# A change to a kernel

A Trainium2 kernel in Tile for eight cores. Each change is traced through the code before it is run; then its result is given, and at the end why.

## The inputs

From the reference program:

~~~python
kernel_name = 'mk_vit_tower_d1_tok_img2048_r4_ff6c5d'
~~~

The reference program's inputs, by name, type and shape, before any split over the cores:

~~~text
x: bfloat16 [16, 192, 64, 2]
L0_tok_log_dt: bfloat16 [192]
L0_tok_B_ri: bfloat16 [192, 64, 2]
L0_tok_inv_A_real: bfloat16 [192, 64]
L0_tok_A_imag: bfloat16 [192, 64]
L0_attn_Wq: bfloat16 [512, 512]
L0_attn_Wk: bfloat16 [512, 512]
L0_attn_Wv: bfloat16 [512, 1024]
L0_attn_Wg: bfloat16 [512, 1024]
L0_attn_Wo: bfloat16 [1024, 512]
L0_attn_g_norm_weight: bfloat16 [128]
L0_ffn_W_gate: bfloat16 [16, 512]
L0_ffn_W_qkv: bfloat16 [1536, 512]
~~~

## The kernel

This version passes the check below.

~~~python
import numpy as np
import ml_dtypes
import concourse.bass as bass
import concourse.tile as tile
from concourse import mybir
from concourse.libnrt import PhysicalAddress, get_dma_mask_from_physical, logical_to_physical_core_id
F32 = mybir.dt.float32
BF = mybir.dt.bfloat16
ALU = mybir.AluOpType
ACTF = mybir.ActivationFunctionType
AX = mybir.AxisListType
NCORES = 8
TL = 24
T = 192
HID = 512
GROUPS = [list(range(8))]
MAGIC = 12582912.0
TWO_PI = 6.283185
INV_2PI = float(1.0 / (2.0 * np.pi))
ORDER = [int(c) for c in "0000000001121212121200120211112121221222221"]
SQA = (0, 1)
LMIN, LMAX = 1.0e-20, 1.0e30
LJ = (1.0, 0.0, 128.0, 256.0, 384.0)
KSCALE = float(1.0 / np.sqrt(32.0))
def input_shard_spec():
    ax = ("core_a", "core_b", "hbm")
    return {
        "x": (None, ax, None, None),
        "L0_tok_log_dt": (ax,),
        "L0_ffn_W_qkv": (ax, None),
        "L0_tok_B_ri": (ax, None, None),
        "L0_tok_inv_A_real": (ax, None),
        "L0_tok_A_imag": (ax, None),
    }
def _bf(a):
    return np.ascontiguousarray(a.astype(ml_dtypes.bfloat16))
def _consts():
    p = np.arange(128)
    c = {}
    c["ident"] = np.eye(128, dtype=np.float32)
    c["nident"] = -np.eye(128, dtype=np.float32)
    swap = np.zeros((128, 128), np.float32)
    for m in range(128):
        swap[(m // 64) * 64 + ((m % 64) + 32) % 64, m] = 1.0
    c["swap"] = swap
    c["ones512"] = np.full((128, 128), 1.0 / 512, np.float32)
    c["m0"] = (p[None, :] >= p[:, None]).astype(np.float32)
    c["m2"] = c["m0"] * (p[None, :] // 64 == p[:, None] // 64)
    c["ones128"] = np.full((128, 128), 1.0 / 128, np.float32)
    sb = np.zeros((128, 16), np.float32)
    for h in range(32):
        sb[h, h % 16] = 128.0
    c["selb"] = sb
    c["iota"] = np.tile(np.arange(16, dtype=np.float32)[None], (128, 1))
    names = ["ident", "nident", "ones512", "swap", "m0", "m2", "ones128", "selb", "iota"]
    offs, o = {}, 0
    for n in names:
        offs[n] = (o, c[n].shape[1])
        o += c[n].shape[1]
    cst = _bf(np.concatenate([c[n] for n in names], 1))
    bm = np.zeros((96, 5 * TL + TL * 128), np.float32)
    for g in range(3):
        for t in range(TL):
            for j, l in enumerate(LJ):
                bm[g * 32 + t, j * TL + t] = l
            bm[g * 32 + t, 5 * TL + t * 128:5 * TL + (t + 1) * 128] = np.arange(128)
    bm[24] = 1.0
    bmat = _bf(bm)
    li = np.zeros((128, 5, 64), np.float32)
    li[24, 3] = 0.25
    lhs0 = _bf(li.reshape(128, 320))
    d = np.arange(64)
    inv_freq = 1.0 / 10000.0 ** (np.arange(0, 64, 2) / 64.0)
    t = np.arange(T)
    fr = t[None, :] * inv_freq[d % 32][:, None]
    cos, sin = np.cos(fr), np.sin(fr) * np.where(d < 32, -1.0, 1.0)[:, None]
    rt = np.zeros((128, 4, 4, T), np.float64)
    for h in range(8):
        l2 = np.log2(1.0 - 2.0 ** (-5.0 - h))
        gq = 2.0 ** (l2 * t) / 8.0
        gk = 2.0 ** (-l2 * t)
        r = slice((h % 2) * 64, (h % 2) * 64 + 64)
        rt[r, 0, h // 2] = cos * gq
        rt[r, 1, h // 2] = sin * gq
        rt[r, 2, h // 2] = cos * gk
        rt[r, 3, h // 2] = sin * gk
    rope = _bf(rt.reshape(128, 4 * 4 * T).astype(np.float32))
    return cst, offs, bmat, rope, lhs0
def kernel(tc, ins, outs):
    nc = tc.nc
    out = outs[0]
    V, S, G, PE = nc.vector, nc.scalar, nc.gpsimd, nc.tensor
    cst_np, offs, bmat_np, rope_np, lhs0_np = _consts()
    cst_d = nc.inline_tensor(cst_np, name="k_cst")
    bmat_d = nc.inline_tensor(bmat_np, name="k_bmat")
    rope_d = nc.inline_tensor(rope_np, name="k_rope")
    lhs0_d = nc.inline_tensor(lhs0_np, name="k_lhs0")
    ic_np = np.zeros((128, 2), np.float32)
    ic_np[64:, 0] = 1.0
    ic_np[:64, 1] = 1.0
    ic_d = nc.inline_tensor(ic_np, name="k_ic")
    from contextlib import ExitStack
    with ExitStack() as es:
        cp = es.enter_context(tc.tile_pool(name="cp", bufs=1))
        es2 = ExitStack()
        sp_ = es2.enter_context(tc.tile_pool(name="ssm", bufs=1))
        pools = {"ps": es2.enter_context(tc.tile_pool(name="ps", bufs=8, space=bass.MemoryType.PSUM))}
        def bank(dt=F32):
            return pools["ps"].tile([128, 512 if dt == F32 else 1024], dt, name="bk" if dt == F32 else "bkb", tag="bk")
        def pair():
            return bank()[:, 0:384].rearrange("p (j t) -> p j t", j=2)
        warm = sp_.tile([128, 512], BF, name="warm")
        V.memset(warm[:], 0.0)
        wps = bank()
        for i in range(11):
            PE.matmul(out=wps[:], lhsT=warm[:, 0:128], rhs=warm[:], start=True, stop=True)
        S.preload_act_table_set("natural_log_exp_and_others")
        ldt = sp_.tile([TL, 1], BF, name="ldt")
        nc.sync.dma_start(out=ldt[:], in_=ins["L0_tok_log_dt"][:].rearrange("(t o) -> t o", o=1))
        prm = sp_.tile([TL, 2, 64], BF, name="prm")
        nc.sync.dma_start(out=prm[:, 1, :], in_=ins["L0_tok_inv_A_real"][:, :])
        nc.sync.dma_start(out=prm[:, 0, :], in_=ins["L0_tok_A_imag"][:, :])
        NB = 5 * TL + TL * 128
        bmat = sp_.tile([128, NB], BF, name="bmat")
        V.memset(bmat[96:128, :], 0.0)
        nc.sync.dma_start(out=bmat[0:96, 0:1144], in_=bmat_d[:, 0:1144])
        lhs = sp_.tile([128, 320], BF, name="lhs")
        nc.sync.dma_start(out=lhs[:], in_=lhs0_d[:, :])
        nc.sync.dma_start(out=bmat[0:96, 1144:], in_=bmat_d[:, 1144:])
        cst = cp.tile([128, cst_np.shape[1]], BF, name="cst")
        nc.sync.dma_start(out=cst[:, 0:384], in_=cst_d[:, 0:384])
        bri = sp_.tile([TL, 64, 2], BF, name="bri")
        nc.gpsimd.dma_start(out=bri[:], in_=ins["L0_tok_B_ri"][:, :, :])
        ic = sp_.tile([128, 2], F32, name="ic")
        nc.gpsimd.dma_start(out=ic[:], in_=ic_d[:, :])
        cx = sp_.tile([128, 3, 128], BF, name="cx")
        xf = ins["x"][:, :, :, :].rearrange("c t n r -> (c t) (n r)")
        nc.sync.dma_start(out=cx[:], in_=xf.rearrange("(k p) f -> p k f", p=128))
        eps = cp.tile([128, 1], F32, name="eps")
        G.memset(eps[:], 1e-5)
        def cc(name, rows=128):
            o, n = offs[name]
            return cst[0:rows, o:o + n]
        rope = cp.tile([128, 4, 4, T], BF, name="rope")
        wq = cp.tile([128, 4, 512], BF, name="wq")
        wkk = cp.tile([128, 4, 512], BF, name="wkk")
        wv = cp.tile([128, 4, 1024], BF, name="wv")
        wg = cp.tile([128, 4, 1024], BF, name="wg")
        wo = cp.tile([128, 8, 512], BF, name="wo")
        gt = [cp.tile([128, 8, 512], BF, name=f"gath{i}") for i in range(3)]
        wfT = cp.tile([128, 24, 4, 64], BF, name="wfT")
        wfq = cp.tile([128, 4, 512], BF, name="wfq")
        wsend = cp.tile([128, 832], BF, name="wsend")
        wgT = wsend[:, 768:832].rearrange("p (a c) -> p a c", a=4)
        gnw = cp.tile([128, 1], BF, name="gnw")
        def ld(t, n):
            nc.sync.dma_start(out=t[:], in_=ins[n][:, :].rearrange("(k p) f -> p k f", p=128))
        ld(wq, "L0_attn_Wq")
        ld(wkk, "L0_attn_Wk")
        wf0 = sp_.tile([128, 512], BF, name="wf0")
        nc.sync.dma_start(out=wf0[:], in_=ins["L0_ffn_W_qkv"][0:128, :])
        wf1 = sp_.tile([64, 512], BF, name="wf1")
        nc.sync.dma_start(out=wf1[:], in_=ins["L0_ffn_W_qkv"][128:192, :])
        wgate = sp_.tile([16, 512], BF, name="wgate")
        nc.sync.dma_start(out=wgate[:], in_=ins["L0_ffn_W_gate"][:, :])
        nc.sync.dma_start(out=cst[:, 384:], in_=cst_d[:, 384:])
        nc.sync.dma_start(out=rope[:], in_=rope_d[:, :].rearrange("p (w m t) -> p w m t", w=4, m=4))
        ld(wg, "L0_attn_Wg")
        ld(wv, "L0_attn_Wv")
        nc.sync.dma_start(out=gnw[:], in_=ins["L0_attn_g_norm_weight"][:].rearrange("(p o) -> p o", o=1))
        ident = cc("ident")
        recvn = [cp.tile([128, 8, 4 * TL], BF, name=f"recvn{b}") for b in range(2)]
        recvh = [cp.tile([128, 8, 4 * TL], BF, name=f"recvh{b}") for b in range(2)]
        es4 = ExitStack()
        col0 = es4.enter_context(tc.collective(replica_groups=GROUPS, shared_outs=[x[:] for x in recvn + recvh] + [wfT[:]], sems=5))
        def transpose_w():
            tp = bank(BF)
            o = tp[:, 0:768].rearrange("p (j a c) -> p j a c", j=3, a=4)
            for a in range(4):
                sl = slice(a * 128, (a + 1) * 128)
                PE.transpose(out=o[:, 0:2, a], in_=wf0[:, sl], identity=ident)
                PE.transpose(out=o[:, 2, a], in_=wf1[:, sl], identity=ident[0:64, 0:64])
                PE.transpose(out=tp[:, 768 + a * 16:768 + (a + 1) * 16], in_=wgate[:, sl], identity=ident[0:16, 0:16])
            return tp
        def actset(n):
            S.preload_act_table_set(n)
        dt = sp_.tile([TL, 1], F32, name="dt")
        S.activation(out=dt[:], in_=ldt[:], func=ACTF.Exp)
        ea = sp_.tile([TL, 64], F32, name="ea")
        S.activation(out=ea[:], in_=prm[:, 1, :], func=ACTF.Exp)
        src = sp_.tile([TL, 2, 64], F32, name="src")
        V.tensor_scalar(out=src[:, 0, :], in0=ea[:], scalar1=dt[:], scalar2=-1.0, op0=ALU.mult, op1=ALU.mult)
        u0 = sp_.tile([TL, 64], F32, name="u0")
        V.tensor_scalar(out=u0[:], in0=prm[:, 0, :], scalar1=dt[:], scalar2=INV_2PI, op0=ALU.mult, op1=ALU.mult)
        ur = sp_.tile([TL, 64], F32, name="ur")
        V.tensor_scalar(out=ur[:], in0=u0[:], scalar1=MAGIC, scalar2=-MAGIC, op0=ALU.add, op1=ALU.add)
        V.tensor_tensor(out=src[:, 1, :], in0=u0[:], in1=ur[:], op=ALU.subtract)
        def put(r, s3, eng):
            l5 = lhs[r:r + TL, :].rearrange("p (s n) -> p s n", n=64)
            if eng is V:
                V.tensor_copy(out=l5[:, 2:5], in_=s3[:, 1, :].unsqueeze(1).broadcast_to([TL, 3, 64]))
            else:
                S.activation(out=l5[:, 0:2], in_=s3[:, 0, :].unsqueeze(1).broadcast_to([TL, 2, 64]), func=ACTF.Copy)
        hi = sp_.tile([TL, 2, 64], BF, name="hi")
        V.tensor_copy(out=hi[:], in_=src[:])
        r1 = sp_.tile([TL, 2, 64], F32, name="r1")
        V.tensor_tensor(out=r1[:], in0=src[:], in1=hi[:], op=ALU.subtract)
        mid = sp_.tile([TL, 2, 64], BF, name="mid")
        V.tensor_copy(out=mid[:], in_=r1[:])
        lo = sp_.tile([TL, 2, 64], BF, name="lo")
        V.tensor_tensor(out=lo[:], in0=r1[:], in1=mid[:], op=ALU.subtract)
        for r, t_ in ((0, hi), (32, mid), (64, lo)):
            put(r, t_, S)
            put(r, t_, V)
        lhr, lhu, lhv = lhs[:, 0:128], lhs[:, 128:256], lhs[:, 192:320]
        def gm(a, b_, nm, op=ALU.mult):
            o = sp_.tile([TL, 64], F32, name=nm)
            G.tensor_tensor(out=o[:], in0=a, in1=b_, op=op)
            return o
        Ai, Br, Bi = prm[:, 0, :], bri[:, :, 0], bri[:, :, 1]
        a2s = gm(Ai, Ai, "a2s")
        e2s = gm(ea[:], ea[:], "e2s")
        den = gm(e2s[:], a2s[:], "den", ALU.add)
        rden = sp_.tile([TL, 64], F32, name="rden")
        rcp = V.reciprocal(out=rden[:], in_=den[:])
        x1 = gm(Bi, Ai, "x1")
        x2 = gm(Br, ea[:], "x2")
        n1 = gm(x1[:], x2[:], "n1", ALU.subtract)
        x3 = gm(Br, Ai, "x3")
        x4 = gm(Bi, ea[:], "x4")
        n2 = gm(x3[:], x4[:], "n2", ALU.add)
        nrden = sp_.tile([TL, 64], F32, name="nrden")
        G.tensor_scalar(out=nrden[:], in0=rden[:], scalar1=-1.0, scalar2=1.0, op0=ALU.mult, op1=ALU.mult)
        strip = sp_.tile([TL, 7, 64], F32, name="strip")
        G.tensor_tensor(out=strip[:, 1, :], in0=n1[:], in1=rden[:], op=ALU.mult)
        for blks, n_, rd in (((2, 6), n2, rden), ((0, 4), n2, nrden), ((3, 5), n1, nrden)):
            for k in blks:
                G.tensor_tensor(out=strip[:, k, :], in0=n_[:], in1=rd[:], op=ALU.mult)
        sthi = sp_.tile([TL, 7, 64], BF, name="sthi")
        G.tensor_copy(out=sthi[:], in_=strip[:])
        stlo = sp_.tile([TL, 7, 64], BF, name="stlo")
        G.tensor_tensor(out=stlo[:], in0=strip[:], in1=sthi[:], op=ALU.subtract)
        NS = 5 * TL
        spt = bank()
        for x, lw in enumerate((lhu, lhv)):
            PE.matmul(out=spt[:, x * NS:(x + 1) * NS], lhsT=lw, rhs=bmat[:, 0:NS], start=True, stop=True)
        rsm = sp_.tile([128, 2 * NS], BF, name="rsm")
        V.tensor_scalar(out=rsm[:], in0=spt[:, 0:2 * NS], scalar1=MAGIC, scalar2=-MAGIC, op0=ALU.add, op1=ALU.add)
        for x, lw in enumerate((lhu, lhv)):
            PE.matmul(out=spt[:, x * NS:(x + 1) * NS], lhsT=lw, rhs=bmat[:, 0:NS], start=True, stop=False)
            PE.matmul(out=spt[:, x * NS:(x + 1) * NS], lhsT=cc("nident"), rhs=rsm[:, x * NS:(x + 1) * NS], start=False, stop=True)
        spr = bank()
        PE.matmul(out=spr[:, 0:NS], lhsT=lhr, rhs=bmat[:, 0:NS], start=True, stop=True)
        Ds = sp_.tile([128, NS], F32, name="Ds")
        S.activation(out=Ds[:], in_=spr[:, 0:NS], func=ACTF.Exp)
        NCH, CT = 6, 4
        D = sp_.tile([128, TL * 128], BF, name="D")
        E2 = sp_.tile([128, TL, 128], BF, name="E2")
        vps = []
        lastD = None
        Cs = sp_.tile([128, 2, 16, TL], BF, name="Cs")
        tbl = sp_.tile([128, 2, 4, TL], F32, name="tbl")
        def c_tables():
            cps = bank(BF)[:, 0:768].rearrange("p (w x) -> p w x", w=2)
            for w in range(2):
                for k in range(3):
                    lw = cx[:, k, :].rearrange("p (n r) -> p r n", r=2)[:, w, :]
                    for s2 in range(2):
                        PE.transpose(out=cps[s2 * 64:(s2 + 1) * 64, w, k * 128:(k + 1) * 128], in_=lw, identity=ident)
            return cps
        def c_copy(w):
            o = Cs[:, w, :, :].rearrange("p (b d) t -> p d b t", b=2)
            return S.activation(out=o, in_=cps[:, w].rearrange("p (d b t) -> p d b t", d=8, b=2), func=ACTF.Copy)
        def rp_(ch):
            c0 = NS + ch * 512
            rp = bank()
            PE.matmul(out=rp[:], lhsT=lhr, rhs=bmat[:, c0:c0 + 512], start=True, stop=True)
            return S.activation(out=D[:, ch * 512:(ch + 1) * 512], in_=rp[:], func=ACTF.Exp)
        def vp_(ch):
            vp = bank()
            c0 = NS + ch * 512
            PE.matmul(out=vp[:], lhsT=lhu, rhs=bmat[:, c0:c0 + 512], start=True, stop=True)
            rb = sp_.tile([128, 512], BF, name="rb", bufs=3)
            with tc.issue_after(rcp.ins):
                V.tensor_scalar(out=rb[:], in0=vp[:], scalar1=MAGIC, scalar2=-MAGIC, op0=ALU.add, op1=ALU.add)
            vps.append((vp, rb))
        def sub_(ch):
            vp, rb = vps[ch]
            c0 = NS + ch * 512
            PE.matmul(out=vp[:], lhsT=lhu, rhs=bmat[:, c0:c0 + 512], start=True, stop=False)
            PE.matmul(out=vp[:], lhsT=cc("nident"), rhs=rb[:], start=False, stop=True)
        for ch in range(NCH):
            vp_(ch)
            lastD = rp_(ch)
            if ch >= 2:
                sub_(ch - 2)
        sub_(NCH - 2)
        sub_(NCH - 1)
        tp8 = bank()
        for k, st in enumerate((0, 1, 5, 4, 5, 4, 2, 3)):
            for part in (sthi, stlo):
                PE.matmul(out=tp8[:, k * TL:(k + 1) * TL], lhsT=part[:, st:st + 2, :].rearrange("p s n -> p (s n)"), rhs=ident[0:TL, 0:TL], start=(part is sthi), stop=(part is stlo))
        cps = c_tables()
        wtp = transpose_w()
        with tc.issue_after(lastD.ins):
            actset("silu_and_others")
            ss = sp_.tile([128, 2, 5, TL], F32, name="ss")
            S.activation(out=ss[:].rearrange("p x j t -> p (x j t)"), in_=spt[:, 0:2 * NS], func=ACTF.Sin, scale=TWO_PI)
            X = sp_.tile([128, 2, 5, TL], F32, name="X")
            V.tensor_tensor(out=X[:], in0=ss[:], in1=Ds[:].rearrange("p (j t) -> p j t", j=5).unsqueeze(1).broadcast_to([128, 2, 5, TL]), op=ALU.mult)
            Xp = sp_.tile([128, 2, TL], F32, name="Xp")
            V.tensor_tensor(out=Xp[:], in0=X[:, :, 0, :], in1=ic[:].unsqueeze(2).broadcast_to([128, 2, TL]), op=ALU.subtract)
            V.tensor_scalar(out=tbl[:].rearrange("p x k t -> p (x k t)"), in0=tp8[:, 0:8 * TL], scalar1=2.0, scalar2=None, op0=ALU.mult)
            pr = sp_.tile([128, 2, 4, TL], F32, name="pr")
            V.tensor_tensor(out=pr[:], in0=tbl[:], in1=Xp[:].unsqueeze(2).broadcast_to([128, 2, 4, TL]), op=ALU.mult)
            cf = sp_.tile([128, 4, TL], F32, name="cf")
            V.tensor_tensor(out=cf[:], in0=pr[:, 0], in1=pr[:, 1], op=ALU.add)
            y1 = sp_.tile([128, 2, 4, TL], F32, name="y1")
            V.tensor_tensor(out=y1[:], in0=X[:, 0, 1:5, :].unsqueeze(1).broadcast_to([128, 2, 4, TL]), in1=cf[:, 0:2].unsqueeze(2).broadcast_to([128, 2, 4, TL]), op=ALU.mult)
            y2 = sp_.tile([128, 2, 4, TL], F32, name="y2")
            V.tensor_tensor(out=y2[:], in0=X[:, 1, 1:5, :].unsqueeze(1).broadcast_to([128, 2, 4, TL]), in1=cf[:, 2:4].unsqueeze(2).broadcast_to([128, 2, 4, TL]), op=ALU.mult)
            YW = sp_.tile([128, 2, 4, TL], BF, name="YW")
            V.tensor_tensor(out=YW[:], in0=y1[:], in1=y2[:], op=ALU.add)
            LCH = 3
            lt = TL // LCH
            tsl = [slice(ch * lt, (ch + 1) * lt) for ch in range(LCH)]
            P12 = [[sp_.tile([128, 4, 16, lt], BF, name=f"P{ch}{w}") for w in range(2)] for ch in range(LCH)]
            def coef(ch):
                for w in range(2):
                    lastC = V.tensor_tensor(out=P12[ch][w][:], in0=Cs[:, w, :, tsl[ch]].unsqueeze(1).broadcast_to([128, 4, 16, lt]), in1=YW[:, w, :, tsl[ch]].unsqueeze(2).broadcast_to([128, 4, 16, lt]), op=ALU.mult)
                return lastC
            sns = []
            def sine(ch):
                sn = sp_.tile([128, 512], BF, name="sn", bufs=6)
                sns.append(sn)
                r = S.activation(out=sn[:], in_=vps[ch][0][:], func=ACTF.Sin, scale=TWO_PI)
                for _ in range(1 if ch < 1 else 0):
                    PE.matmul(out=spt[:], lhsT=warm[:, 0:128], rhs=sn[:], start=True, stop=True)
                return r
            def e2_(ch, eng):
                return eng.tensor_tensor(out=E2[:, ch * CT:(ch + 1) * CT, :].rearrange("p t b -> p (t b)"), in0=sns[ch][:], in1=D[:, ch * 512:(ch + 1) * 512], op=ALU.mult)
            sine(0)
            sine(1)
            for ch in range(2, NCH):
                lastS = sine(ch)
            with tc.issue_after(lastS.ins):
                c_copy(0)
                lastS = c_copy(1)
            for ch in (0, 1, 2, 5):
                lastP = e2_(ch, G)
            coef(0)
            e2_(3, V)
            lastC = coef(1)
            with tc.issue_after(lastC.ins):
                e2_(4, V)
            coef(2)
        sh = cp.tile([128, 16, 4, TL], BF, name="sh")
        sn_ = cp.tile([128, 16, 4, TL], BF, name="snrm")
        with tc.issue_after(lastS.ins):
            actset("natural_log_exp_and_others")
            kpss = []
            for ch in range(LCH):
                kps = bank()
                kpss.append(kps)
                for tt in range(lt):
                    for w in range(2):
                        PE.matmul(out=kps[:, tt * 64:(tt + 1) * 64], lhsT=E2[:, ch * lt + tt, :], rhs=P12[ch][w][:, :, :, tt].rearrange("p a c -> p (a c)"), start=(w == 0), stop=(w == 1))
                S.activation(out=sh[:, :, :, tsl[ch]].rearrange("p c a t -> p t a c"), in_=kps[:].rearrange("p (t a c) -> p t a c", t=lt, a=4), func=ACTF.Copy)
            hcs, vss = [], []
            def center(ch):
                ts = tsl[ch]
                mp = bank()
                for a in range(4):
                    r = PE.matmul(out=mp[:, 0:128], lhsT=cc("ones512"), rhs=sh[:, :, a, ts], start=(a == 0), stop=(a == 3))
                hc = sp_.tile([128, 16, 4, lt], BF, name="hc", bufs=3)
                V.tensor_tensor(out=hc[:], in0=sh[:, :, :, ts], in1=mp[:, 0:128].rearrange("p (c t) -> p c t", c=16).unsqueeze(2).broadcast_to([128, 16, 4, lt]), op=ALU.subtract)
                hcs.append(hc)
                if ch:
                    return r
                if ch == 0:
                    PE.matmul(out=kpss[0][:], lhsT=warm[:, 0:128], rhs=hc[:].rearrange("p c a t -> p (c a t)"), start=True, stop=True)
            def square(ch):
                hc = hcs[ch]
                sq = sp_.tile([128, 16, 4, lt], BF, name="sq", bufs=3)
                if ch in SQA:
                    S.activation(out=sq[:], in_=hc[:], func=ACTF.Square)
                else:
                    V.tensor_tensor(out=sq[:], in0=hc[:], in1=hc[:], op=ALU.mult)
                vp = bank()
                for a in range(4):
                    PE.matmul(out=vp[:, 0:128], lhsT=cc("ones512"), rhs=sq[:, :, a, :], start=(a == 0), stop=(a == 3))
                vss.append(vp)
            for ch in range(LCH):
                lastM = center(ch)
            with tc.issue_after(lastM.ins):
                for ch in range(LCH):
                    square(ch)
            lnvs, lastL = [None] * LCH, lastS
            def lnvar(ch):
                lnvs[ch] = sp_.tile([128, 128], F32, name="lnv", bufs=3)
                return S.activation(out=lnvs[ch][:], in_=vss[ch][:, 0:128], func=ACTF.Ln, bias=eps[:])
            def norm(ch):
                rstd = sp_.tile([128, 16, lt], BF, name="rstd", bufs=3)
                r = S.activation(out=rstd[:].rearrange("p c t -> p (c t)"), in_=lnvs[ch][:], func=ACTF.Exp, scale=-0.5)
                V.tensor_tensor(out=sn_[:, :, :, tsl[ch]], in0=hcs[ch][:], in1=rstd[:].unsqueeze(2).broadcast_to([128, 16, 4, lt]), op=ALU.mult)
                for _ in range(2 if ch < 2 else 5):
                    PE.matmul(out=kpss[0][:], lhsT=warm[:, 0:128], rhs=sn_[:, :, :, tsl[ch]].rearrange("p c a t -> p (c a) t"), start=True, stop=True)
                return r
            for f, ch in ((lnvar, 0), (lnvar, 1), (norm, 0), (norm, 1), (lnvar, 2), (norm, 2)):
                with tc.issue_after(lastL.ins):
                    lastL = f(ch)
        with tc.issue_after(lastL.ins):
            actset("silu_and_others")
            S.activation(out=wsend[:], in_=wtp[:, 0:832], func=ACTF.Copy)
        xs = [(recvn[0], sn_, 0), (recvn[1], sn_, 1), (recvh[0], sh, 0), (recvh[1], sh, 1)]
        for (dst, sr, b), sem in zip(xs, col0.sems):
            col0.remote_dma_broadcast_einops(dst[:], sr[:, b * 8:(b + 1) * 8].rearrange("p d a t -> p d (a t)"), remote_sem=sem, rearrange="R p S f -> S p R f")
        col0.remote_dma_broadcast_einops(wfT[:].rearrange("p (r j) a c -> p r (j a c)", j=3), wsend[:, 0:768], remote_sem=col0.sems[4], repeat="R p f -> S p R f")
        col0.wait_inc(col0.sems[4], 16, acquire=[wfT[:]])
        for (dst, sr, b), sem in zip(xs, col0.sems):
            col0.wait_inc(sem, 16, acquire=[dst[:]])
        es4.close()
        es2.close()
        wks = [es.enter_context(tc.tile_pool(name=f"wk{u}", bufs=1, reuse_waits="tile")) for u in range(3)]
        pss = [es.enter_context(tc.tile_pool(name=f"ps{u}", bufs=(3, 3, 2)[u], space=bass.MemoryType.PSUM, reuse_waits="tile")) for u in range(3)]
        ksz = [cp.tile([128, 4, 128], BF, name=f"ksz{u}") for u in range(3)]
        vsa = [cp.tile([128, 33], BF, name=f"vsa{u}") for u in range(3)]
        p2f = cp.tile([128, 4224], BF, name="p2f")
        p2x = p2f[:].rearrange("p (b x) -> p b x", x=2112)[:, :, 0:2048].rearrange("p b (h z q) -> p h b z q", z=2, q=64)[:, :, :, 0, :]
        p2m = [p2f[:, b * 2048:(b + 1) * 2048].rearrange("p (h q) -> p h q", q=128) for b in range(2)]
        with tc.issue_after(lastP.ins):
            for u in range(3):
                G.memset(ksz[u][:], 0.0)
                G.memset(vsa[u][:, 32:33], 1.0)
            G.memset(p2f[:], 0.0)
        zgs = [cp.tile([128, 8, 128], BF, name=f"zg{u}") for u in range(3)]
        hns = [cp.tile([128, 4, 128], BF, name=f"hn{u}") for u in range(3)]
        hrs = [cp.tile([128, 4, 128], BF, name=f"hr{u}") for u in range(3)]
        def load_h(eng, dst, src, b):
            v = src[b][:].rearrange("p r (a t) -> p a r t", a=4)
            m, t = dst[b], dst[2][:, :, b * 64:(b + 1) * 64]
            eng.tensor_copy(out=m[:, :, 0:120].rearrange("p a (r t) -> p a r t", r=5), in_=v[:, :, 0:5, :])
            eng.tensor_copy(out=m[:, :, 120:128], in_=v[:, :, 5, 0:8])
            eng.tensor_copy(out=t[:, :, 0:16], in_=v[:, :, 5, 8:24])
            return eng.tensor_copy(out=t[:, :, 16:64].rearrange("p a (r t) -> p a r t", r=2), in_=v[:, :, 6:8, :])
        def bk4():
            return bank()[:].rearrange("p (m t) -> p m t", m=4)
        def proj(dst, w, col0, rhs, evac):
            for mq in range(dst.shape[1] // 4):
                pt = bk4()
                for j in range(4):
                    c = col0 + (mq * 4 + j) * 128
                    for a in range(4):
                        PE.matmul(out=pt[:, j], lhsT=w[:, a, c:c + 128], rhs=rhs[:, a, :], start=(a == 0), stop=(a == 3))
                r = evac(dst[:, mq * 4:mq * 4 + 4, :], pt)
            return r
        def acopy(o, i):
            return S.activation(out=o, in_=i, func=ACTF.Copy)
        def gate(u):
            return proj(zgs[u], wg, 0, hns[u], lambda o, i: S.activation(out=o, in_=i, func=ACTF.Silu))
        def rot(u, x, w, m=slice(0, 4)):
            if u < 2:
                return x, rope[:, w, :, 0:128]
            return x.rearrange("p m (b t) -> p m b t", b=2), rope[:, w, :, 128:192].unsqueeze(2).broadcast_to([128, 4, 2, 64])
        def qk(u):
            wk = wks[u]
            roped = []
            for wi, wt in ((0, wq), (2, wkk)):
                qb = wk.tile([128, 4, 128], BF, name="qb", tag="t15", bufs=3)
                r1 = wk.tile([128, 4, 128], BF, name="r1", tag="t15", bufs=3)
                r2 = wk.tile([128, 4, 128], BF, name="r2", tag="t15", bufs=3)
                proj(qb, wt, 0, hns[u], acopy)
                pt = bk4()
                for m in range(4):
                    PE.matmul(out=pt[:, m], lhsT=cc("swap"), rhs=qb[:, m, :], start=True, stop=True)
                x, tb = rot(u, qb[:], wi)
                (V if u == 0 else G).tensor_tensor(out=rot(u, r1[:], wi)[0], in0=x, in1=tb, op=ALU.mult)
                x, tb = rot(u, pt, wi + 1)
                V.tensor_tensor(out=rot(u, r2[:], wi)[0], in0=x, in1=tb, op=ALU.mult)
                ro = cp.tile([128, 4, 128], BF, name=f"ro{wi}_{u}")
                V.tensor_tensor(out=ro[:], in0=r1[:], in1=r2[:], op=ALU.add)
                roped.append(ro)
            return roped
        qks, vss_ = [None] * 3, [None] * 3
        safe = cp.tile([128, 4], BF, name="safe")
        flags = cp.tile([128, 2, 48], BF, name="flags")
        rcs = cp.tile([128, 3, 2, 8], F32, name="rcs")
        safes = cp.tile([128, 8, 4], BF, name="safes")
        again, lasts = [], []
        guard = (cp.tile([128, 128], F32, name="kq"), cp.tile([128, 128], F32, name="qk_"), cp.tile([128, 16], F32, name="nm"),
                 cp.tile([128, 4], F32, name="xm"), cp.tile([128, 4, 128], F32, name="sc"), cp.tile([128, 2, 16], BF, name="nh"),
                 cp.tile([32, 16, 128], BF, name="nT"))
        def true_max(u, p0, fq, mask):
            kq, qk_, nm, xm, sc, nh, nT = guard
            BIG = 1.0e30
            V.tensor_scalar(out=kq[:], in0=mask, scalar1=BIG, scalar2=-BIG, op0=ALU.mult, op1=ALU.add)
            tp = bank(BF)
            PE.transpose(out=tp[:, 0:128], in_=mask, identity=ident)
            V.tensor_scalar(out=qk_[:], in0=tp[:, 0:128], scalar1=BIG, scalar2=-BIG, op0=ALU.mult, op1=ALU.add)
            for m in range(4):
                pt = bk4()
                PE.matmul(out=pt, lhsT=fq[:, m, :], rhs=ksz[u][:], start=True, stop=True)
                V.tensor_tensor(out=sc[:], in0=pt, in1=qk_[:].unsqueeze(1).broadcast_to([128, 4, 128]), op=ALU.add)
                V.tensor_reduce(out=nm[:, m * 4:m * 4 + 4], in_=sc[:], axis=AX.X, op=ALU.max)
                if u == 2:
                    pt = bk4()
                    for b in range(2):
                        r = slice(b * 64, b * 64 + 64)
                        PE.matmul(out=pt[r], lhsT=fq[:, m, r], rhs=ksz[b][:], start=True, stop=True)
                    V.tensor_reduce(out=xm[:], in_=pt, axis=AX.X, op=ALU.max)
                    V.tensor_tensor(out=nm[:, m * 4:m * 4 + 4], in0=nm[:, m * 4:m * 4 + 4], in1=xm[:], op=ALU.max)
            V.tensor_scalar(out=nh[:, 0], in0=nm[:], scalar1=-1.0, scalar2=None, op0=ALU.mult)
            V.tensor_tensor(out=nm[:], in0=nm[:], in1=nh[:, 0], op=ALU.add)
            V.tensor_scalar(out=nh[:, 1], in0=nm[:], scalar1=-1.0, scalar2=None, op0=ALU.mult)
            tp = bank(BF)
            PE.transpose(out=tp[0:32, 0:128], in_=nh[:].rearrange("p i h -> p (i h)"), identity=ident)
            V.tensor_tensor(out=nT[:], in0=tp[0:32, 0:128].unsqueeze(1).broadcast_to([32, 16, 128]), in1=cc("selb", 32).unsqueeze(2).broadcast_to([32, 16, 128]), op=ALU.mult)
            def less_max(g):
                o = bank()[:]
                PE.matmul(out=o, lhsT=cc("ones128", 32), rhs=nT[:, g::4, :], start=True, stop=False)
                return o
            for g in range(4):
                if u == 2:
                    pt = less_max(g).rearrange("p (m b t) -> p m b t", m=4, b=2)
                    for b in range(2):
                        PE.matmul(out=pt[:, :, b], lhsT=ksz[b][:, g, :], rhs=fq[:, :, b * 64:b * 64 + 64], start=False, stop=(b == 1))
                    S.activation(out=p2x[:, g::4], in_=pt, func=ACTF.Exp)
                pt = less_max(g).rearrange("p (m q) -> p m q", m=4)
                PE.matmul(out=pt, lhsT=ksz[u][:, g, :], rhs=fq[:], start=False, stop=True)
                V.tensor_tensor(out=sc[:], in0=pt, in1=kq[:].unsqueeze(1).broadcast_to([128, 4, 128]), op=ALU.add)
                S.activation(out=p0[:, g::4, :], in_=sc[:], func=ACTF.Exp)
        def unit(u):
            wk, hn, zg = wks[u], hns[u], zgs[u]
            mask = cc("m0" if u < 2 else "m2")
            mask4 = mask.unsqueeze(1).broadcast_to([128, 4, 128])
            qks[u] = qr, kr = qk(u)
            p0 = wk.tile([128, 16, 128], BF, name="p0")
            if u == 2:
                G.memset(p0[:], 0.0)
            yield
            v = cp.tile([128, 1024], BF, name=f"v{u}")
            vss_[u] = v
            for n in range(2):
                vp = bank()
                for a in range(4):
                    PE.matmul(out=vp[:], lhsT=hn[:, a, :], rhs=wv[:, a, n * 512:(n + 1) * 512], start=(a == 0), stop=(a == 3))
                acopy(v[:, n * 512:(n + 1) * 512], vp[:])
            yield
            s0 = wk.tile([128, 2, 4, 128], BF, name="s0", tag="tA")
            s2 = wk.tile([128, 2, 4, 2, 64], BF, name="s2", tag="s2") if u == 2 else None
            for e in range(2):
                r = slice(e * 64, e * 64 + 64)
                pt = bk4()
                for m in range(4):
                    PE.matmul(out=pt[:, m], lhsT=kr[r, m, :], rhs=qr[r, m, :], start=True, stop=True)
                V.tensor_tensor(out=s0[:, e], in0=pt, in1=mask4, op=ALU.mult)
                if u == 2:
                    pt = bank()[:].rearrange("p (m b t) -> p m b t", m=4, b=2)
                    for m in range(4):
                        for b in range(2):
                            PE.matmul(out=pt[:, m, b], lhsT=qks[b][1][r, m, :], rhs=qr[r, m, b * 64:(b + 1) * 64], start=True, stop=True)
                    acopy(s2[:, e], pt)
            yield
            z = wk.tile([128, 8, 128], BF, name="z", tag="z")
            osqs = []
            for hh in range(2):
                pt = bk4()
                for j in range(4):
                    h = hh * 4 + j
                    e, m = h % 2, h // 2
                    hs = slice(h * 128, (h + 1) * 128)
                    PE.matmul(out=pt[:, j], lhsT=v[:, hs], rhs=s0[:, e, m, :], start=True, stop=(u < 2))
                    if u == 2:
                        for b in range(2):
                            PE.matmul(out=pt[:, j, b * 64:(b + 1) * 64], lhsT=vss_[b][:, hs], rhs=s2[:, e, m, b, :], start=False, stop=(b == 1))
                osq = wk.tile([128, 4, 128], BF, name=f"osq{hh}")
                S.activation(out=osq[:], in_=pt, func=ACTF.Square)
                V.tensor_tensor(out=z[:, hh * 4:hh * 4 + 4, :], in0=pt, in1=zg[:, hh * 4:hh * 4 + 4, :], op=ALU.mult)
                osqs.append(osq)
            z2 = wk.tile([128, 8, 128], BF, name="z2", tag="tA")
            for hh in range(2):
                ms = bank()
                PE.matmul(out=ms[:], lhsT=cc("ones128"), rhs=osqs[hh][:].rearrange("p j t -> p (j t)"), start=True, stop=True)
                lnm = wk.tile([128, 512], F32, name="lnm", tag="f2")
                S.activation(out=lnm[:], in_=ms[:], func=ACTF.Ln, bias=eps[:])
                rms = wk.tile([128, 512], BF, name=f"rms{hh}")
                S.activation(out=rms[:], in_=lnm[:], func=ACTF.Exp, scale=-0.5)
                V.tensor_tensor(out=z2[:, hh * 4:hh * 4 + 4, :].rearrange("p j t -> p (j t)"), in0=rms[:], in1=z[:, hh * 4:hh * 4 + 4, :].rearrange("p j t -> p (j t)"), op=ALU.mult)
            yield
            yield
            xp = bank()
            for a in range(4):
                PE.matmul(out=xp[:, a * 128:(a + 1) * 128], lhsT=hrs[u][:, a, :], rhs=ident, start=(a == 0), stop=False)
            for h in range(8):
                PE.matmul(out=xp[:], lhsT=z2[:, h, :], rhs=wo[:, h, :], start=False, stop=(h == 7))
            x2 = wk.tile([128, 512], F32, name="x2")
            st = wk.tile([128, 6], F32, name="st")
            V.bn_stats(out=st[:], in_=xp[:])
            acopy(x2[:], xp[:])
            ag = wk.tile([128, 2], F32, name="ag")
            V.bn_aggr(out=ag[:], in_=st[:])
            lv = wk.tile([128, 1], F32, name="lv")
            S.activation(out=lv[:], in_=ag[:, 1:2], func=ACTF.Ln, bias=eps[:])
            rsd = wk.tile([128, 1], F32, name="rsd")
            S.activation(out=rsd[:], in_=lv[:], func=ACTF.Exp, scale=-0.5)
            xn = wk.tile([128, 512], BF, name="xn", tag="t15", bufs=3)
            V.tensor_scalar(out=xn[:], in0=x2[:], scalar1=ag[:, 0:1], scalar2=rsd[:], op0=ALU.subtract, op1=ALU.mult)
            tp = bank(BF)
            for a in range(4):
                PE.transpose(out=tp[:, a * 128:(a + 1) * 128], in_=xn[:, a * 128:(a + 1) * 128], identity=ident)
            xnT = wk.tile([128, 4, 128], BF, name="xnT")
            V.tensor_copy(out=xnT[:].rearrange("p a c -> p (a c)"), in_=tp[:, 0:512])
            yield
            gp = bank()
            for a in range(4):
                PE.matmul(out=gp[:, 0:16], lhsT=xnT[:, a, :], rhs=wgT[:, a, :], start=(a == 0), stop=(a == 3))
            mx = wk.tile([128, 8], F32, name="mx")
            V.max(out=mx[:], in_=gp[:, 0:16])
            mi = wk.tile([128, 8], mybir.dt.uint32, name="mi")
            V.max_index(out=mi[:], in_max=mx[:], in_values=gp[:, 0:16])
            mif = wk.tile([128, 1], F32, name="mif")
            V.tensor_copy(out=mif[:], in_=mi[:, 0:1])
            ind = wk.tile([128, 2, 16], F32, name="ind")
            V.tensor_scalar(out=ind[:, 0], in0=cc("iota"), scalar1=mif[:], scalar2=KSCALE, op0=ALU.is_equal, op1=ALU.mult)
            V.tensor_scalar(out=ind[:, 1], in0=cc("iota"), scalar1=mif[:], scalar2=None, op0=ALU.is_equal)
            nmx = wk.tile([128, 1], F32, name="nmx")
            V.tensor_scalar(out=nmx[:], in0=mx[:, 0:1], scalar1=-1.0, scalar2=None, op0=ALU.mult)
            eg = wk.tile([128, 16], F32, name="eg")
            esum = wk.tile([128, 1], F32, name="esum")
            S.activation(out=eg[:], in_=gp[:, 0:16], func=ACTF.Exp, bias=nmx[:], accum_out=esum[:])
            top = wk.tile([128, 1], F32, name="top")
            V.reciprocal(out=top[:], in_=esum[:])
            yield
            def cross(m0):
                use(0)
                for m in (m0, m0 + 1):
                    pt = bank()[:].rearrange("p (g b t) -> p g b t", g=4, b=2)
                    for g in range(4):
                        for b in range(2):
                            PE.matmul(out=pt[:, g, b], lhsT=ksz[b][:, g, :], rhs=fq[:, m, b * 64:(b + 1) * 64], start=True, stop=True)
                    S.activation(out=p2x[:, m * 4:m * 4 + 4], in_=pt, func=ACTF.Exp)
            sel = []
            for w in range(2):
                pt = bank()
                for a in range(4):
                    PE.matmul(out=pt[:], lhsT=xnT[:, a, :], rhs=wfT[:, (w + 1) * 8:(w + 2) * 8, a, :], start=(a == 0), stop=(a == 3))
                mk = wk.tile([128, 32, 16], BF, name=f"mk{w}", tag="t15", bufs=3)
                V.tensor_tensor(out=mk[:], in0=pt[:].rearrange("p (h d) -> p d h", h=16), in1=ind[:, w].unsqueeze(1).broadcast_to([128, 32, 16]), op=ALU.mult)
                sl = wk.tile([128, 32], BF, name=f"sel{w}")
                if w == 0:
                    with nc.allow_low_precision("one nonzero term"):
                        V.tensor_reduce(out=sl[:], in_=mk[:], axis=AX.X, op=ALU.add)
                else:
                    with nc.allow_low_precision("one nonzero term"):
                        for n in (8, 4, 2, 1):
                            G.tensor_tensor(out=sl[:].unsqueeze(2) if n == 1 else mk[:, :, 0:n], in0=mk[:, :, 0:n], in1=mk[:, :, n:2 * n], op=ALU.add)
                    G.tensor_scalar(out=vsa[u][:, 0:32], in0=sl[:], scalar1=top[:], scalar2=1.0, op0=ALU.mult, op1=ALU.mult)
                sel.append(sl)
                yield
                if w == 0:
                    fq = wk.tile([128, 4, 128], BF, name="fq")
                    proj(fq, wfq, 0, xnT, acopy)
                    yield
                if u == 2:
                    cross(2 * w)
                    yield
            tp = bank(BF)
            PE.transpose(out=tp[0:32, 0:128], in_=sel[0][:], identity=ident)
            for g in range(4):
                r = slice(g * 32, g * 32 + 32)
                (V.tensor_copy(out=ksz[u][r, g, :], in_=tp[0:32, 0:128]) if "sad"[u] == 'd' or ("sad"[u] == 's' and g % 2 == 0) else acopy(ksz[u][r, g, :], tp[0:32, 0:128]))
            yield
            again.append((u, p0, fq, x2))
            pv, send = attend(u, p0, x2)
            for m in range(4):
                if u == 2:
                    if m % 2:
                        use(2)
                        pt = bank()[:].rearrange("p (h t) -> p h t", h=8)
                        for h in range(8):
                            for b in range(2):
                                r = slice(b * 64, b * 64 + 64)
                                PE.matmul(out=pt[r, h], lhsT=ksz[2][:, h % 4, r], rhs=fq[:, m - 1 + h // 4, r], start=True, stop=True)
                        e2 = wk.tile([128, 8, 64], BF, name="e2", tag="z" if m == 1 else "s2")
                        S.activation(out=e2[:], in_=pt, func=ACTF.Exp)
                        for b in range(2):
                            r = slice(b * 64, b * 64 + 64)
                            V.tensor_tensor(out=p0[r, m * 4 - 4:m * 4 + 4, r], in0=e2[r], in1=cc("m0")[r, r].unsqueeze(1).broadcast_to([64, 8, 64]), op=ALU.mult)
                        if m == 1:
                            use(1)
                            pv(0)
                    continue
                pt = bk4()
                for g in range(4):
                    PE.matmul(out=pt[:, g], lhsT=ksz[u][:, g, :], rhs=fq[:, m, :], start=True, stop=True)
                pc = p0[:, m * 4:m * 4 + 4, :]
                S.activation(out=pc, in_=pt, func=ACTF.Exp)
                V.tensor_tensor(out=pc, in0=pc, in1=mask4, op=ALU.mult)
                if m % 2:
                    yield
            if u < 2:
                pv(0)
            else:
                use(1)
            pv(1)
            send(cols[0])
            if u == 2:
                fm = wk.tile([128, 1], BF, name="fm")
                V.tensor_scalar(out=flags[:, 0], in0=rcs[:].rearrange("p u h x -> p (u h x)"), scalar1=1.0 / LMAX, scalar2=None, op0=ALU.is_ge)
                V.tensor_scalar(out=flags[:, 1], in0=rcs[:].rearrange("p u h x -> p (u h x)"), scalar1=1.0 / LMIN, scalar2=None, op0=ALU.is_le)
                V.tensor_reduce(out=fm[:], in_=flags[:], axis=AX.XY, op=ALU.min)
                bp = bank()
                PE.matmul(out=bp[:, 0:4], lhsT=cc("ones128"), rhs=fm[:].broadcast_to([128, 4]), start=True, stop=True)
                V.tensor_scalar(out=safe[:], in0=bp[:, 0:4], scalar1=1.0, scalar2=None, op0=ALU.is_ge)
                col = cols[0]
                col.remote_dma_broadcast_einops(safes[:], safe[:], remote_sem=col.sems[5], repeat="R p f -> S p R f")
                col.wait_inc(col.sems[5], 16, acquire=[safes[:]])
            yield
        def to_rank0(col, u, pieces):
            for arm in tc.SwitchCoreId([mybir.EngineType.Pool, mybir.EngineType.SP], n=128):
                base = arm.logical - arm.logical % NCORES
                phys = [logical_to_physical_core_id(base + r, arm.node_id_4) for r in range(NCORES)]
                me = arm.logical % NCORES
                to = PhysicalAddress.from_phys(phys[0], node_id=arm.node_id_4)
                masks = [get_dma_mask_from_physical(p, phys[0]) for p in phys]
                for i, (src, dst, sem) in enumerate(pieces):
                    if me == 0:
                        col.wait_inc(sem, sum(bin(m).count("1") for m in masks[1:]), acquire=[dst])
                    else:
                        col.remote_dma(dst[:, me, :], src, remote_sem=sem, pid=to.pnc, routing_id=to.rid, dma_engine_mask=masks[me])
                if me == 0:
                    for i, (src, dst, sem) in enumerate(pieces):
                        store(u, i, dst, slice(0, 8))
        od = out[:, :, :].rearrange("(r b) t f -> b t r f", b=2)
        def attend(u, p0, x2, ots_=None):
            wk = wks[u]
            yn = wk.tile([128, 512], F32, name="yn", tag="f2")
            npc = 2 if u else 1
            w = 512 // npc
            dsts = [gt[u][:].rearrange("p r f -> p (r f)")[:, i * 8 * w:(i + 1) * 8 * w].rearrange("p (r f) -> p r f", r=8) for i in range(npc)]
            ots = ots_ or [d[:, 0, :] for d in dsts]
            def pv(hh):
                yp = bank()
                for j in range(8):
                    h = hh * 8 + j
                    o = yp[:, j * 33:j * 33 + 33]
                    PE.matmul(out=o, lhsT=p0[:, h, :], rhs=vsa[u][:], start=True, stop=(u < 2))
                    if u == 2:
                        for b in range(2):
                            PE.matmul(out=o, lhsT=p2m[b][:, h, :], rhs=vsa[b][:], start=False, stop=(b == 1))
                yv = yp[:, 0:264].rearrange("p (h d) -> p h d", d=33)
                rc = rcs[:, u, hh].unsqueeze(2)
                V.reciprocal(out=rc, in_=yv[:, :, 32:33])
                V.tensor_tensor(out=yn[:, hh * 256:(hh + 1) * 256].rearrange("p (h d) -> p h d", d=32), in0=yv[:, :, 0:32], in1=rc.broadcast_to([128, 8, 32]), op=ALU.mult)
                if hh + npc >= 2:
                    i = hh + npc - 2
                    f = slice(i * w, (i + 1) * w)
                    lasts.append((V if u == 2 else G).tensor_tensor(out=ots[i], in0=yn[:, f], in1=x2[:, f], op=ALU.add))
            def send(col=None):
                if col is not None:
                    to_rank0(col, u, [(ots[i], dsts[i], col.sems[2 * u - 1 + i if u else 0]) for i in range(npc)])
                    return
                with tc.collective(replica_groups=GROUPS, shared_outs=[gt[u][:]], sems=npc) as col:
                    for i in range(npc):
                        col.remote_dma_broadcast_einops(dsts[i], ots[i], remote_sem=col.sems[i], repeat="R p f -> S p R f")
                    for i in range(npc):
                        col.wait_inc(col.sems[i], 16, acquire=[dsts[i]])
                for i in range(npc):
                    store(u, i, dsts[i], slice(0, 8), G)
            return pv, send
        def store(u, i, src, r, eng=nc.sync):
            w = src.shape[2]
            f = slice(i * w, (i + 1) * w)
            if u < 2:
                eng.dma_start(out=od[u, 0:128, r, f], in_=src)
            else:
                for b in range(2):
                    eng.dma_start(out=od[b, 128:192, r, f], in_=src[b * 64:(b + 1) * 64])
        def use(u):
            pools["ps"] = pss[u]
        gens = [unit(u) for u in range(3)]
        load_h(V, hns, recvn, 0)
        lastH = load_h(V, hns, recvn, 1)
        with tc.issue_after(lastH.ins):
            V.memset(wo[:, 0, 0:1], 0.0)
        ld(wo, "L0_attn_Wo")
        load_h(G, hrs, recvh, 0)
        load_h(G, hrs, recvh, 1)
        gnf = cp.tile([128, 1], F32, name="gnf")
        G.tensor_copy(out=gnf[:], in_=gnw[:])
        for h in range(8):
            G.tensor_scalar(out=wo[:, h, :], in0=wo[:, h, :], scalar1=gnf[:], scalar2=1.0, op0=ALU.mult, op1=ALU.mult)
        use(0)
        next(gens[0])
        gate(0)
        use(1)
        gate(1)
        use(2)
        lastG = gate(2)
        with tc.issue_after(lastG.ins):
            actset("natural_log_exp_and_others")
            use(0)
            next(gens[0])
            for a in range(4):
                G.tensor_copy(out=wfq[:, a, :].rearrange("p (j c) -> p j c", j=8), in_=wfT[:, 0:8, a, :])
            es3 = ExitStack()
            cols = [es3.enter_context(tc.collective(replica_groups=GROUPS, shared_outs=[g[:] for g in gt] + [safes[:]], sems=6))]
            nst = [1, 0, 0]
            def step(u):
                use(0 if u == 2 and nst[2] >= 6 else u)
                nst[u] += 1
                next(gens[u], None)
            for u in ORDER:
                step(u)
            es3.close()
            with tc.issue_after(lasts[4].ins):
                allsafe = cp.tile([1, 1], mybir.dt.int32, name="allsafe")
                V.tensor_reduce(out=allsafe[:], in_=safes[0:1], axis=AX.XY, op=ALU.min)
            rv = nc.values_load(allsafe[:], min_val=0, max_val=1)
            with tc.If(rv < 1):
                for u, p0, fq, x2 in again[:]:
                    use(u)
                    true_max(u, p0, fq, cc("m0" if u < 2 else "m2"))
                for u, p0, fq, x2 in again[:]:
                    use(u)
                    n = 2 if u else 1
                    pv, send = attend(u, p0, x2, [wks[u].tile([128, 512 // n], BF, name=f"ot{i}")[:] for i in range(n)])
                    pv(0)
                    pv(1)
                    send()
~~~

## The check

Each version is built for the chip and then run in the instruction-level simulator with its race detector on. The run must end, and the outputs must be finite and agree with the reference within bounds. A version can fail by a data race, a semaphore race, a deadlock, NaN or inf, wrong values, a read of memory that it has not written, or a refusal by the build. The simulator fills memory that was never written with NaN and refuses most reads of bytes that still belong to an earlier tile. Tile gives a tile its slot at its first write; tiles of one tag take their slots in the order in which the code first writes them, while other ready work may be reordered; a deadlock over slots is found when the kernel is built.

## Change 1, to the kernel above

~~~diff
--- before.py
+++ after.py
@@ -17,7 +17,7 @@
 MAGIC = 12582912.0
 TWO_PI = 6.283185
 INV_2PI = float(1.0 / (2.0 * np.pi))
-ORDER = [int(c) for c in "0000000001121212121200120211112121221222221"]
+ORDER = [int(c) for c in "0000000001121212121200120211112122122222211"]
 SQA = (0, 1)
 LMIN, LMAX = 1.0e-20, 1.0e30
 LJ = (1.0, 0.0, 128.0, 256.0, 384.0)
~~~

### Trace

1. The diff has one hunk. The string `ORDER` keeps its first 33 digits and changes its tail from `1221222221` to `2122222211`. It alters the order in which `step(u)` advances the three `unit` generators. No shape, tag or semaphore count is edited. What moves is the emission order of segments that use `rcs`, `flags`, `lasts`, `gt`, `safes`, the PSUM pools and `cols[0]`.

2. Does each generator still get enough steps? After nine zeros, the old remainder is `1121212121200120211112121221222221` and the new one `1121212121200120211112122122222211`. Each has 34 digits: 3 zeros, 15 ones, 16 twos. Unit 0 gets 12 steps plus two explicit `next(gens[0])`, so 14. Unit 1 gets 15 and unit 2 gets 16. Nothing is dropped.

3. Segments by yield, for u < 2: 1 qk, 2 v, 3 s0, 4 z2, 5 empty, 6 xnT, 7 gate, 8 sel0, 9 fq, 10 sel1 with `vsa`, 11 `ksz`, 12 the m=0,1 exps, 13 the m=2,3 exps, 14 `pv(0)`, `pv(1)`, `send`. For u = 2: 8 sel0, 9 fq, 10 `cross(0)`, 11 sel1, 12 `cross(2)`, 13 `ksz`, and 14 everything else, because its m loop ends each trip in `continue` with no yield. Segment 14 of unit 2 therefore holds the attention, both `pv` calls, `send` and the `flags` block.

4. Positions in the 34-digit remainder, from 0. Old ones: segment 12 at 22, 13 at 24, 14 at 27, exhaustion at 33. Old twos: 10 at 25, 11 at 26, 12 at 28, 13 at 29, 14 at 30. New ones: 12 at 22, 13 at 25, 14 at 32, exhaustion at 33. New twos: 9 at 23, 10 at 24, 11 at 26, 12 at 27, 13 at 28, 14 at 29. The order of the two segments 14 is reversed: unit 2 now finishes at 29 and unit 1 at 32.

5. Does an earlier `cross(0)` read `ksz[1]` too soon? `cross` reads `ksz[b]` for b = 0, 1. Unit 1 writes `ksz[1]` in segment 11 at position 20, and unit 0 has written `ksz[0]` earlier still. Position 24 is later than both. Unit 2's `pv` also reads `vsa[1]`, written at position 19. These reads are covered.

6. What else does unit 2's segment 14 take from unit 1? The guard reads `in0=rcs[:].rearrange("p u h x -> p (u h x)")`, which is all 3 × 2 × 8 = 48 columns. The writers are `rc = rcs[:, u, hh].unsqueeze(2)` and `V.reciprocal(out=rc, ...)` inside `pv(hh)`. Columns 0–15 come from unit 0, 16–31 from unit 1 and 32–47 from unit 2.

7. Are columns 0–15 ready? Unit 0's last zero is remainder position 15, its fourteenth next, so both its `pv` calls have been emitted. Columns 32–47 are written by `pv(0)` and `pv(1)` just before the guard. Columns 16–31 belong to unit 1's segment 14, now at 32, three steps after the guard at 29. `rcs` has no memset, and `attend` holds the only writers.

8. Could scheduling rescue the read? Dependencies follow traced order: the guard comes first, so unit 1's reciprocals become later writes over a read, ordered after it. At the guard, 16 of the 48 columns have never been written on any core. `rcs` is a single `cp` tile whose slot is already live through unit 0's writes, so those bytes hold the simulator's fill.

9. Might the value be harmless? A comparison that treats NaN as false would yield 0, then `safe` 0, and the `If` arm would recompute the outputs. That concerns the numbers only; the unwritten read has still happened, in both `flags` instructions.

10. Remaining places. `lasts` still has five entries, but `lasts[4]` is now unit 1's GpSimd add rather than unit 2's Vector add. The `allsafe` reduction reads `safes`, which carries its own acquire. Semaphore indices stay `2 * u - 1 + i`: 1, 2 for unit 1 and 3, 4 for unit 2, with 5 for `safes`. All cores trace the same order, so no crossed wait appears.

11. Weighing: the guard consumes unit 1's reciprocal sums before any instruction makes them, on every schedule and every core. The forecast is a read of never-written memory in `rcs[:, 1]`, with NaN on the way as the nearest alternative label.

Verdict before the run: it reads memory that it has not written, or goes out of bounds (chance of passing: 4 in 100).

### Result

The version read memory that it had not written, or went out of bounds.

~~~text
concourse.bass_interp.WorkerFailure: Worker process crashed during simulation: 1 (exit code 1), 5 (exit code 1), 7 (exit code 1), 8 (exit code 1)
Worker 1 raised RuntimeError: Attempt to read data for sbuf tensor rcs_577 (id: 123) accessed memory that's partially uninitialized
(The other workers' errors are in this exception's `raised`, and on stderr.)
~~~

## Trying a fix

Steps 6 to 8 of the trace found this fault: `rcs_577` is the `rcs` tile, partially unwritten because unit 1's 16 columns come after the guard at position 29. The guard must follow unit 1's `pv(1)`, now the last. Step 10's `lasts[4]` is then a GpSimd add, so the Vector reduction gets a Vector anchor.

~~~diff
--- before.py
+++ after.py
@@ -705,5 +705,5 @@
             pv(1)
             send(cols[0])
-            if u == 2:
+            if u == 1:
                 fm = wk.tile([128, 1], BF, name="fm")
                 V.tensor_scalar(out=flags[:, 0], in0=rcs[:].rearrange("p u h x -> p (u h x)"), scalar1=1.0 / LMAX, scalar2=None, op0=ALU.is_ge)
@@ -712,5 +712,5 @@
                 bp = bank()
                 PE.matmul(out=bp[:, 0:4], lhsT=cc("ones128"), rhs=fm[:].broadcast_to([128, 4]), start=True, stop=True)
-                V.tensor_scalar(out=safe[:], in0=bp[:, 0:4], scalar1=1.0, scalar2=None, op0=ALU.is_ge)
+                lasts.append(V.tensor_scalar(out=safe[:], in0=bp[:, 0:4], scalar1=1.0, scalar2=None, op0=ALU.is_ge))
                 col = cols[0]
                 col.remote_dma_broadcast_einops(safes[:], safe[:], remote_sem=col.sems[5], repeat="R p f -> S p R f")
@@ -814,5 +814,5 @@
                 step(u)
             es3.close()
-            with tc.issue_after(lasts[4].ins):
+            with tc.issue_after(lasts[5].ins):
                 allsafe = cp.tile([1, 1], mybir.dt.int32, name="allsafe")
                 V.tensor_reduce(out=allsafe[:], in_=safes[0:1], axis=AX.XY, op=ALU.min)
~~~

At position 32 units 0 and 2 have finished, so all 48 columns of `rcs` are written before both `flags` reads. `lasts` holds five adds and then the `safe` comparison, so `lasts[5]` keeps the `allsafe` wait behind it on VectorE. The small `fm` tile moves from one pool to another, and the semaphore counts stay. The remaining risk is the reversed order of the two `to_rank0` switches, which use separate semaphores and disjoint destinations. Chance of passing: 87 in 100.

The patched version passed the check.

The run confirms that the guard, traced after unit 1's `pv(1)`, finds all its columns of `rcs` written; the patched version was not run on a chip. The patch cures the fault and keeps the new `ORDER` whole. It gives up only a guard inside unit 2's segment, which could not be right there. No run tested the `lasts[5]` hunk alone, so the need for a Vector anchor is not proven. Putting unit 1's last segment before unit 2's in `ORDER` would also mend it, but takes back part of the change.

## Why change 1 failed

The rule comes from the check and the message: a version can fail by a read of bytes never written, as here by the `flags` reads of `rcs`. Before the change, unit 1's 14th segment stood at position 27 and unit 2's, with the guard, at 30. That order alone protected the guard's read.

On a chip (not run) the guard would judge unit 1 by stale SBUF bytes, so it could miss out-of-range sums or take the fallback needlessly.

The trace in hindsight. The forecast was right, and for the real cause. Steps 6 and 7 decided it, and both hold.

Step 9 rests on a condition, how a comparison treats NaN, that the code does not settle, and the forecast does not depend on it. The result settles the doubt left in step 11 between an unwritten read and NaN. It does not test the `lasts[4]` remark in step 10; in the patched version `lasts[4]` is still unit 1's GpSimd add, but the `allsafe` reduction is anchored on `lasts[5]`, the Vector comparison that writes `safe`.

To carry over. When a change reorders the steps of interleaved generators, find each instruction that reads a tile which other generators fill in part or in whole, and check that each segment that first writes bytes it reads is emitted before it.
